# Windowed k-nearest graph convolution followed by a depthwise inverted-residual block

A Trainium2 kernel in raw Bass, and a series of changes to it. Each change is traced through the code, then its result is given.

The kernel is written engine by engine, and every engine walks the same sequence of images, each cut into 32 slots, with part of an extra image before the first and after the last. In a slot each step handles one pair of 8×8 windows, the pairs staggered from step to step: scores on the tensor engine, top-8 indices on the vector engine, a one-hot gather by matmul, a Gelu on the scalar engine and a maximum on the vector engine. Between these steps, tables such as `W1_AT` and `W2_AT` schedule "misc" jobs, which rotate through three PSUM banks counted by `misc_ready` and `misc_evac`. The second half of the block works on strips of 16 rows: expansion, nine depthwise taps, projection, the residual addition by accumulating DMA from the pool queue, and the store from the sync queue. Explicit semaphore counts, computed from image, slot and strip numbers, order all accesses across engines.

## The inputs

The reference program's inputs, by name, type and shape:

~~~text
x: float32 [16, 96, 64, 64]
L0_conv_fc1_w: float32 [96, 96]
L0_conv_fc1_b: float32 [96]
L0_conv_fc1_s: float32 [96]
L0_conv_fc1_t: float32 [96]
L0_conv_ew: float32 [192, 192]
L0_conv_eb: float32 [192]
L0_conv_es: float32 [192]
L0_conv_et: float32 [192]
L0_conv_fc2_w: float32 [96, 192]
L0_conv_fc2_b: float32 [96]
L0_conv_fc2_s: float32 [96]
L0_conv_fc2_t: float32 [96]
L1_conv_w1: float32 [576, 96]
L1_conv_g1: float32 [576]
L1_conv_b1: float32 [576]
L1_conv_m1: float32 [576]
L1_conv_v1: float32 [576]
L1_conv_wd: float32 [576, 1, 3, 3]
L1_conv_gd: float32 [576]
L1_conv_bd: float32 [576]
L1_conv_md: float32 [576]
L1_conv_vd: float32 [576]
L1_conv_w2: float32 [96, 576]
L1_conv_g2: float32 [96]
L1_conv_b2: float32 [96]
L1_conv_m2: float32 [96]
L1_conv_v2: float32 [96]
~~~

## The kernel

This version passes the check below. Parts that the changes do not touch are left out, as marked.

~~~python
import concourse.bass as bass
from concourse import mybir
from contextlib import ExitStack
B, C, H, W = 16, 96, 64, 64
WS = 8
NODES = WS * WS
O = 2 * C
KN = 8
HID = 576
FULL, HALF = HID // 128, HID % 128
PAIRS = (H // WS) * (W // WS) // 2
CHUNKS = H // WS
PPC = PAIRS // CHUNKS
CW = WS * W
STRIP = 16
STRIPS = H // STRIP
SLOTS = PAIRS // STRIPS
TAPS = 9
MISC = 3
PADW = W + 2
ONE128 = 128
NPAIRS, NSTRIPS = B * PAIRS, B * STRIPS
def valid(v, n):
    return not isinstance(v, int) or 0 <= v < n
FC1_AT = {5: (0, 7), 6: (1, 0), 13: (1, 1), 14: (1, 2), 21: (1, 3), 22: (1, 4), 29: (1, 5), 30: (1, 6)}
SSQ_AT = {2: (0, 5), 3: (0, 6), 6: (0, 7), 10: (1, 0), 18: (1, 1), 19: (1, 2), 22: (1, 3), 26: (1, 4)}
FC1_FIRST = {16: (1, 0), 17: (1, 1), 19: (1, 2), 20: (1, 3), 22: (1, 4), 29: (1, 5), 30: (1, 6)}
SSQ_FIRST = {17: (1, 0), 18: (1, 1), 20: (1, 2), 22: (1, 3), 26: (1, 4)}
NORMS_AT = 7
INV_AT = {8: 0}
ROWS_AT = 9
XN_AT = {11: 0, 12: 1, 13: 2, 14: 3}
W1_AT = {-1: [(0, 0), (0, 1), (0, 2)], 0: [(1, 0)], 1: [(1, 1), (1, 2)], 2: [(2, 0), (2, 1), (2, 2)],
         3: [(3, 0), (3, 1), (3, 2)], 4: [(4, 0), (4, 2)]}
KEEP_AT = {-2: (0, 1), 2: (2, 3)}
UPPER_AT, LOWER_AT = {2: FULL}, {5: FULL}
TAP0_AT = {}
TAP0_LATE = {0: [0], 1: [1], 3: [2], 4: [3], 5: [4]}
RELU2_AT = {6: [0], 7: [1], 10: [2, 4], 11: [3]}
W2_AT = {12: 0, 14: 1, 15: 2, 16: 3}
TAP_COUNTS = [3, 4, 4, 4, 5, 5, 5, 4, 2]
PRODUCT_AT = {0: 0, 1: 1, 6: 2, 7: 3}
SUM_AT = {5: (0,), 6: (1,), 9: (2,), 10: (3,)}
SELF_AT = {2: 'self_half', 3: 'self_full', 4: 'self_half', 5: 'self_full'}
ORDER = ('ssq', 'fc1', 'inv', 'self_full', 'self_half', 'fc2', 'w1', 'w2')
ADD_AT = {o + 1: q for o, q in W2_AT.items() if q % 2 == 1}
STORE_AT = {o + 2: q for o, q in W2_AT.items() if q % 2 == 1}
FIRST = [(g, k) for k in range(1, TAPS - 1) for g in (0, 1)]
SECOND = [(2, 1), (3, 1), (2, 2), (3, 2), (4, 1), (2, 3), (3, 3), (4, 2), (2, 4), (4, 3), (3, 4), (2, 5), (4, 4), (3, 5),
          (2, 6), (4, 5), (3, 6), (2, 7), (4, 6), (3, 7), (4, 7), (4, 8)]
TAP_AT = {2 + n: (FIRST + SECOND)[sum(TAP_COUNTS[:n]):sum(TAP_COUNTS[:n + 1])]
          for n in range(len(TAP_COUNTS))}
def w1_slot(gr, m):
    return next(o for o, parts in W1_AT.items() if (gr, m) in parts)
def w1_last(t, gr):
    return (gr, 2 if t == 0 else 1 if gr < FULL else 0)
def due_in(table, b, p):
    found = []
    for o in sorted(table, reverse=True):
        if (p - o) % SLOTS == 0:
            k = (p - o) // SLOTS - 2
            if valid(STRIPS * b + k, NSTRIPS):
                found.append((o, k % STRIPS, STRIPS * b + k, table[o]))
    return found
def misc_jobs(b, p):
    jobs = []
    half = p // 16
    bi = b + half
    c0 = 4 if half == 0 else 0
    q = p % 16
    first = isinstance(b, int) and b < 0
    for kind, table in (("ssq", SSQ_FIRST if first else SSQ_AT), ("fc1", FC1_FIRST if first else FC1_AT)):
        if p in table:
            ahead, c = table[p]
            if valid(b + ahead, B):
                jobs.append((kind, b + ahead, c))
    if q in INV_AT and valid(bi, B):
        jobs.append(("inv", bi, c0 + INV_AT[q]))
    if p % SLOTS in SELF_AT and valid(b, B):
        jobs.append((SELF_AT[p % SLOTS], b, p // PPC))
    if p % 4 == 1:
        bc, c = (b, (p - 5) // 4) if p >= 5 else (b - 1, CHUNKS - 1)
        if valid(bc, B):
            jobs.append(("fc2", bc, c))
    for _, t, s, fours in due_in(W2_AT, b, p):
        jobs.append(("w2", t, s, fours))
    for _, t, s, parts in due_in(W1_AT, b, p):
        jobs += [("w1", t, s, part) for part in parts if part[1] < 2 or t == 0]
    jobs.sort(key=lambda job: ORDER.index(job[0]))
    return jobs
PART_STARTS = (0.25, 0.5, 0.75)
def part_of(jobs, part):
    return [k for k in range(len(jobs)) if sum(k >= f * len(jobs) for f in PART_STARTS) == part]
def jobs_in(b, upto=PAIRS):
    return sum(len(misc_jobs(b, p)) for p in range(16 if b < 0 else 0, upto))
PER_IMAGE = jobs_in(1)
BEFORE = {-1: 0, 0: jobs_in(-1)}
# ... lines 98 to 101 left out
def jobs_before(b):
    return BEFORE[b] if isinstance(b, int) else BEFORE[1] + (b - 1) * PER_IMAGE
def job_at(b, p, kind, which):
    n = 0
    for pp in range(16 if isinstance(b, int) and b < 0 else 0, PAIRS):
        for j in misc_jobs(b, pp):
            n += 1
            if pp == p and j[0] == kind and j[-1] == which:
                return jobs_before(b) + n
    raise AssertionError((b, p, kind, which))
def bank_of(b, p, k):
    if not isinstance(b, int):
        b = 1
    return (jobs_in(b, p) + k) % MISC
def bank_free(b, p, k):
    if not isinstance(b, int):
        b = 1
    i = jobs_in(b, p) + k
    if i >= MISC:
        return MISC
    backs = []
    for n in [] if b < 0 else [jobs_in(0), jobs_in(1)] if b == 1 else [jobs_in(b - 1)]:
        backs += [i + n - j for j in range(n) if j % MISC == i % MISC][-1:]
    return min(backs, default=i + 1)
def when(b, p, ago):
    p -= ago
    return (b, p) if p >= 0 else (b - 1, p + PAIRS)
def tap_number(s, g, k):
    return s * len(FIRST + SECOND) + (FIRST + SECOND).index((g, k)) + 1
def last_tap(s, g):
    return tap_number(s, g, TAPS - 2 if g < FULL else TAPS - 1)
def sums_of(g, start, n):
    return slice(g * STRIP * W + start, g * STRIP * W + start + n)
def due(count):
    return not isinstance(count, int) or count > 0
def build(nc, x, p97, p128, rows97, consts, consts128, consts16, out):
    f32, f16, u32 = mybir.dt.float32, mybir.dt.float16, mybir.dt.uint32
    ALU, ACT, AX = mybir.AluOpType, mybir.ActivationFunctionType, mybir.AxisListType
    ctx = ExitStack()
    with ctx:
        def sb(name, shape, dt=f32):
            return ctx.enter_context(nc.sbuf_tensor(name, shape, dt))
        def pb(name, shape):
            return ctx.enter_context(nc.psum_tensor(name, shape, f32))
        def sem(name):
            return ctx.enter_context(nc.semaphore(name))
# ... lines 148 to 162 left out
        def col97(k):
            return w97[0:C, k:k + 1]
# ... lines 165 to 179 left out
        LK = c16[:, 256:256 + KN * 128].rearrange("p (k m) -> p k m", k=KN)
# ... lines 181 to 190 left out
        rows_dram = nc.dram_tensor("rows_dram", [2, 4 * CW], f32, kind="Internal").ap()
# ... lines 192 to 196 left out
        VU = sb("VU", [128, 2, 2, O])
        MV = sb("MV", [128, 2, 2, KN * NODES])
# ... lines 199 to 206 left out
        acc = sb("acc", [128, 2, (2 * FULL + 1) * STRIP * W // 2])
        tapped = sb("tapped", [128, FULL, STRIP * W])
        res = sb("res", [C, 2, CW])
        pmisc = [pb(f"pmisc{k}", [128, 512]) for k in range(MISC)]
        pscore = pb("pscore", [128, 512])
        pfeat = pb("pfeat", [128, 512])
        pvu = pb("pvu", [128, 512])
        pone = pvu[:, :].rearrange("p (k n) -> p k n", k=KN)
        pg = [pb(f"pg{k}", [128, 512]) for k in range(2)]
        w97_load, param_load, consts_ready, bn_sqrt_in, bn_sqrt_out = (sem(n) for n in (
            "w97_load", "param_load", "consts_ready", "bn_sqrt_in", "bn_sqrt_out"))
        dve_setup, act_setup = sem("dve_setup"), sem("act_setup")
        xin_load = [sem(f"xin_load{k}") for k in range(2)]
        x1_sum = [sem(f"x1_sum{k}") for k in range(4)]
        out_sum = [sem(f"out_sum{k}") for k in range(2)]
        store_done = [sem(f"store_done{k}") for k in range(2)]
        misc_ready, misc_evac = sem("misc_ready"), sem("misc_evac")
        ysq_ready, pool_step, inv_ready, rows_stored, rows_loaded, xn_ready = (sem(n) for n in (
            "ysq_ready", "pool_step", "inv_ready", "rows_stored", "rows_loaded", "xn_ready"))
        xs_ready = sem("xs_ready")
# ... lines 227 to 232 left out
        kept, kept_half = sem("kept"), sem("kept_half")
        product_done = sem("product_done")
        tap_sum = [sem(f"tap_sum{k}") for k in range(FULL)]
        sp_passed, pool_passed, dve_passed = sem("sp_passed"), sem("pool_passed"), sem("dve_passed")
        hid_ready, tap0_done, tap_done, relu_done = (sem(n) for n in (
            "hid_ready", "tap0_done", "tap_done", "relu_done"))
        block = ctx.enter_context(nc.Block())
        def image_loop(eng, image, tail):
            image(-1, 16, PAIRS)
            image(0, 0, PAIRS)
            with eng.Fori(1, B - 2, 2) as b:
                image(b, 0, PAIRS)
                image(b + 1, 0, PAIRS)
            image(B - 1, 0, PAIRS)
            image(B, 0, tail)
        @block.sync
        def _(sp):
            xv = x.rearrange("b c row col -> b c (row col)")
            ov = out.rearrange("b c row col -> b c (row col)")
            def load_half(b, h):
                sp.dma_start(xin[:, h, :], xv[b, :, h * 4 * CW:(h + 1) * 4 * CW]).then_inc(xin_load[h], 16)
            sp.dma_start(w97[:, :], p97).then_inc(w97_load, 16)
            load_half(0, 0)
            sp.dma_start(w128[:, :], p128).then_inc(param_load, 16)
            sp.dma_start(r97[:, :], rows97).then_inc(param_load, 16)
            sp.dma_start(cst[:, :], consts).then_inc(param_load, 16)
            sp.dma_start(eye128[:, :], consts128).then_inc(param_load, 16)
            sp.dma_start(c16f[:, :], consts16).then_inc(param_load, 16)
            load_half(0, 1)
            def broadcast_norms(b, p, bi, h):
# ... lines 263 to 272 left out
                rows = invb[:, :, :].rearrange("p c n -> p (c n)")
                sp.dma_start(rows[0:C, :], rows_dram[0:1, :].to_broadcast([C, 4 * CW])).then_inc(rows_loaded, 16)
                sp.dma_start(rows[C:C + 1, :], rows_dram[1:2, :]).then_inc(rows_loaded, 16)
            def image(b, p0, p1):
                for p in range(p0, p1):
                    h = 1 if p < 16 else 0
                    if p % 16 == ROWS_AT and valid(b if h else b + 1, B):
                        broadcast_norms(b, p, b if h else b + 1, h)
                    if p in (1, 8) and valid(b, B) and valid(b + 1, B):
                        h = p // 8
                        if due(count := CHUNKS * b + 4 * h + 4):
                            sp.wait_ge(ysq_ready, count)
                        sp.sem_inc(sp_passed, 1)
                        load_half(b + 1, h)
                    for o, t, s, gr in due_in(UPPER_AT, b, p):
                        if due(count := last_tap(s - 1, gr)):
                            sp.wait_ge(tap_done, count)
                        sp.sem_inc(sp_passed, 1)
                        if t == 0:
                            sp.dma_start(hpad[0:64, gr, 0, 1:W + 1], zrow[0:64, :]).then_inc(kept_half, 16)
                        else:
                            sp.dma_start(hpad[0:64, gr, 0:2, :], hpad[64:128, gr, 8:10, :]).then_inc(kept_half, 16)
                    for o, t, s, gr in due_in(LOWER_AT, b, p):
                        fb, fp = when(b, p, o - w1_slot(gr, 0))
                        sp.wait_ge(misc_evac, job_at(fb, fp, "w1", (gr, 0)))
                        sp.sem_inc(sp_passed, 1)
                        sp.dma_start(hpad[64:128, gr, 0:2, :], hpad[0:64, gr, 8:10, :]).then_inc(kept_half, 16)
                    for o, t, s, q in due_in(STORE_AT, b, p):
                        sp.wait_ge(out_sum[q // 2], 16 * (s + 1))
                        sp.sem_inc(sp_passed, 1)
                        c = 2 * t + q // 2
                        bs = b if p - o >= 2 * SLOTS else b - 1
                        sp.dma_start(ov[bs, :, c * CW:(c + 1) * CW], res[:, q // 2, :]).then_inc(
                            store_done[q // 2], 16)
            image_loop(sp, image, TAIL)
            for k in range(2):
                sp.wait_ge(store_done[k], 16 * NSTRIPS)
        @block.gpsimd
        def _(pool):
            pool.wait_ge(consts_ready, 2)
            xv = x.rearrange("b c row col -> b c (row col)")
            x1v = x1[:, :, :].rearrange("c row col -> c (row col)")
            def add_input(b, p, bc, c):
                pool.wait_ge(misc_evac, job_at(b, p, "fc2", c))
                pool.sem_inc(pool_passed, 1)
                nc.gpsimd.dma_start(x1v[:, c * CW:(c + 1) * CW], xv[bc, :, c * CW:(c + 1) * CW],
                                    accum_op=ALU.add).then_inc(x1_sum[c % 4], 16)
            def keep(t, s, gr):
                if due(count := last_tap(s - 1, gr)):
                    pool.wait_ge(tap_done, count)
                pool.sem_inc(pool_passed, 1)
                if due(count := FULL * (s - 1) + gr + 1):
                    pool.wait_ge(product_done, count)
                pool.sem_inc(pool_passed, 1)
                if t == 0:
                    nc.gpsimd.tensor_copy(hpad[:, gr, 0, 1:W + 1], zrow[:, :]).then_inc(kept, 1)
                else:
                    nc.gpsimd.tensor_copy(hpad[:, gr, 0:2, :], hpad[:, gr, STRIP:STRIP + 2, :]).then_inc(kept, 1)
            def add_product(t, s, gr):
                pool.wait_ge(product_done, FULL * s + gr + 1)
                pool.sem_inc(pool_passed, 1)
                pool.wait_ge(tap_done, last_tap(s, gr))
                pool.sem_inc(pool_passed, 1)
                nc.gpsimd.dma_start(acc[:, t % 2, sums_of(gr, 0, STRIP * W)], tapped[:, gr, :],
                                    accum_op=ALU.add).then_inc(tap_sum[gr], 16)
            def add_x1(b, p, o, t, s, q):
                fb, fp = when(b, p, 1)
                pool.wait_ge(misc_evac, job_at(fb, fp, "w2", q))
                pool.sem_inc(pool_passed, 1)
                c = 2 * t + q // 2
                nc.gpsimd.dma_start(res[:, q // 2, :], x1v[:, c * CW:(c + 1) * CW],
                                    accum_op=ALU.add).then_inc(out_sum[q // 2], 16)
            def inverse_norms(b, p, bi, h):
                n = 2 * bi + h
                fb, fp = when(b, p, 1)
                if due(count := job_at(fb, fp, "ssq", 4 * h + 3)):
                    pool.wait_ge(misc_evac, count)
                if due(count := 32 * n):
                    pool.wait_ge(rows_loaded, count)
                pool.sem_inc(pool_passed, 1)
                inv = norms[:, 0, :]
                nc.gpsimd.tensor_scalar(clamped[:, :], ssq[:, :], 1e-24, None, ALU.max).then_inc(pool_step, 1)
                pool.wait_ge(pool_step, 4 * n + 1)
                nc.gpsimd.tensor_tensor(inv, clamped[:, :], expo[:, 0:1].to_broadcast([128, 4 * PPC]),
                                        ALU.pow).then_inc(pool_step, 1)
                pool.wait_ge(pool_step, 4 * n + 2)
                nc.gpsimd.tensor_tensor(sqn[:, 0, :], ssq[:, :], inv, ALU.mult).then_inc(pool_step, 1)
                pool.wait_ge(pool_step, 4 * n + 3)
                nc.gpsimd.tensor_tensor(sqn[:, 1, :], sqn[:, 0, :], inv, ALU.mult).then_inc(pool_step, 1)
                pool.wait_ge(pool_step, 4 * n + 4)
                pool.sem_inc(pool_passed, 1)
                nc.gpsimd.tensor_scalar(norms[:, 1, :], sqn[:, 1, :], -0.5, None, ALU.mult).then_inc(inv_ready, 1)
            def stationary_copy(bi, c):
                pool.wait_ge(xn_ready, CHUNKS * bi + c + 1)
                if due(count := PPC * (CHUNKS * bi + c - 3)):
                    pool.wait_ge(score_ready, count)
                pool.sem_inc(pool_passed, 1)
                nc.gpsimd.tensor_copy(xs[0:C, c % 4, :], xn[0:C, c % 4, :]).then_inc(xs_ready, 1)
            def image(b, p0, p1):
                for p in range(p0, p1):
                    h = 1 if p < 16 else 0
                    bi = b if h else b + 1
                    if p % 16 == NORMS_AT and valid(bi, B):
                        inverse_norms(b, p, bi, h)
                    for o, t, s, groups in due_in(KEEP_AT, b, p):
                        for gr in groups:
                            keep(t, s, gr)
                    for o, t, s, groups in due_in(SUM_AT, b, p):
                        for gr in groups:
                            add_product(t, s, gr)
                    for o, t, s, q in due_in(ADD_AT, b, p):
                        add_x1(b, p, o, t, s, q)
                    if p % 16 in XN_AT and valid(bi, B):
                        stationary_copy(bi, 4 * h + XN_AT[p % 16])
                    if p % 4 == 1:
                        bc, c = (b, (p - 5) // 4) if p >= 5 else (b - 1, CHUNKS - 1)
                        if valid(bc, B):
                            add_input(b, p, bc, c)
            image_loop(pool, image, TAIL)
        @block.tensor
        def _(pe):
            def shared_job(b, p, k, job):
                n = jobs_before(b) + jobs_in(b if isinstance(b, int) else 1, p) + k
                if due(count := n - bank_free(b, p, k) + 1):
                    pe.wait_ge(misc_evac, count)
                ps = pmisc[bank_of(b, p, k)]
                kind = job[0]
                if kind == "fc1":
                    bi, c = job[1:]
                    if c % 4 == 0:
                        if due(count := 16 * (bi + 1)):
                            pe.wait_ge(xin_load[c // 4], count)
                    last = nc.tensor.matmul(ps[0:C, :], fc1T, xin[:, c // 4, (c % 4) * CW:(c % 4 + 1) * CW],
                                            start=True, stop=True)
                elif kind == "ssq":
                    bi, c = job[1:]
                    if due(count := CHUNKS * bi + c + 1):
                        pe.wait_ge(ysq_ready, count)
                    for j in range(PPC):
                        last = nc.tensor.matmul(ps[:, j:j + 1], ysq[:, c % 2, j * 128:(j + 1) * 128], ones[:, :],
                                                start=True, stop=True)
                elif kind == "inv":
                    bi, c = job[1:]
                    pe.wait_ge(inv_ready, 2 * bi + c // 4 + 1)
                    last = nc.tensor.matmul(ps[0:8 * PPC, 0:128], norms[:, :, :].rearrange("p k j -> p (k j)"),
                                            eye128[:, :], start=True, stop=True)
                elif kind == "fc2":
                    bc, c = job[1:]
                    if due(count := CHUNKS * bc + c + 1):
                        pe.wait_ge(chunk_ready, count)
                    hc = hid[:, c % 2]
                    pw = ps[0:C, :].rearrange("p (q win n) -> p q win n", q=PPC, win=2)
# ... lines 425 to 439 left out
                elif kind == "w1":
                    t, s, (gr, m) = job[1:]
                    if gr == 0 and m == 0:
                        for c in range(2 * t + 1 if t else 0, min(2 * t + 2, CHUNKS - 1) + 1):
                            pe.wait_ge(x1_sum[c % 4], 8 * (s - t) + 16 * (c // 4 + 1))
                    top = STRIP * t + 1
                    if m == 2:
# ... lines 447 to 458 left out
                else:
                    t, s, q = job[1:]
                    par = t % 2
                    if q == 0:
                        if due(count := 5 * (s + 1)):
                            pe.wait_ge(relu_done, count)
                    for gr in range(FULL):
                        nc.tensor.matmul(ps[0:C, 0:4 * W], w2T[:, gr, :], acc[:, par, sums_of(gr, q * 4 * W, 4 * W)],
                                         start=(gr == 0), stop=False)
                    last = nc.tensor.matmul(ps[0:C, 0:4 * W], w2T[:, FULL + q // 2, :],
                                            acc[:, par, sums_of(FULL, (q % 2) * 4 * W, 4 * W)],
                                            start=False, stop=True)
                last.then_inc(misc_ready, 1)
            def pair(p):
                p %= PAIRS
                return p // PPC, (p % PPC) * 128
            def scores(b, P, p):
                c, o = pair(p)
                if o == 0:
                    if due(count := CHUNKS * b + p // PPC + 1):
                        pe.wait_ge(xs_ready, count)
                if due(count := P):
                    pe.wait_ge(idx_ready, count)
                S = pscore[:, 0:NODES]
                for w in range(2):
                    at = slice(o + 64 * w, o + 64 * w + 64)
                    nc.tensor.matmul(S[64 * w:64 * w + 64, :], xs[:, c % 4, at], xn[:, c % 4, at], start=True, stop=False)
                for w in range(2):
                    last = nc.tensor.matmul(S[64 * w:64 * w + 64, :], Imask, negI, start=False, stop=True)
                last.then_inc(score_ready, 1)
            def feature_transpose(P, p):
                if due(count := P + 1):
                    pe.wait_ge(feat_ready, count)
                if due(count := P):
                    pe.wait_ge(featT_evac, count)
                nc.tensor.matmul(pfeat[:, 0:NODES], feat[:, p % 2, :], I2,
                                 start=True, stop=True).then_inc(featT_ready, 1)
            def expand(P, p):
                if due(count := P + 1):
                    pe.wait_ge(featT_evac, count)
                if due(count := P):
                    pe.wait_ge(vu_evac, count)
                for k in range(KN):
                    last = nc.tensor.matmul(pone[:, k, :], LK[:, k, :], featT[:, p % 2, :], start=True, stop=True)
                last.then_inc(onehot_in, 1)
            def values(P, p):
                c, o = pair(p)
                if due(count := P + 1):
                    pe.wait_ge(onehot_ready, count)
                for w in range(2):
                    nodes = y[:, c, o + NODES * w:o + NODES * (w + 1)]
                    for k in range(2):
                        h = 64 * (w ^ k)
                        last = nc.tensor.matmul(pvu[h:h + 64, O * w:O * (w + 1)], nodes, wVU[:, k, :], start=True,
                                                stop=True)
                last.then_inc(vu_ready, 1)
            def gather(P, p, part):
                n = 3 * P + part
                if due(count := n - 1):
                    pe.wait_ge(gelu_done, count)
                ps = pg[(3 * p + part) % 2]
                r = p % 2
# ... lines 521 to 523 left out
                else:
                    for w in range(2):
                        last = nc.tensor.matmul(ps[64 * w:64 * w + 64, :], VU[:, r, w, ONE128:O], cols[w],
                                                start=True, stop=True)
                last.then_inc(gather_ready, 1)
            pe.wait_ge(consts_ready, 1)
            def image(b, p0, p1):
                for p in range(p0, p1):
                    P = PAIRS * b + p
                    if isinstance(b, int) and b == -1 and p == 16 + NORMS_AT:
                        pe.wait_ge(consts_ready, 2)
                    jobs = misc_jobs(b, p)
                    if valid(P + 3, NPAIRS):
                        scores(b, P + 3, p + 3)
                    if valid(P, NPAIRS):
                        if due(count := P + 1):
                            pe.wait_ge(onehot_ready, count)
                        if due(count := P + 1):
                            pe.wait_ge(vu_evac, count)
                        gather(P, p, 0)
                    if valid(P + 2, NPAIRS):
                        feature_transpose(P + 2, p + 2)
                    for k in part_of(jobs, 0):
                        shared_job(b, p, k, jobs[k])
                    if valid(P + 1, NPAIRS):
                        expand(P + 1, p + 1)
                    if valid(P, NPAIRS):
                        gather(P, p, 1)
                    for k in part_of(jobs, 1):
                        shared_job(b, p, k, jobs[k])
                    for k in part_of(jobs, 2) + part_of(jobs, 3):
                        shared_job(b, p, k, jobs[k])
                    if valid(P + 1, NPAIRS):
                        values(P + 1, p + 1)
                    if valid(P, NPAIRS):
                        gather(P, p, 2)
            image_loop(pe, image, TAIL)
        @block.scalar
        def _(act):
            def shared_evac(b, p, k, job):
                n = jobs_before(b) + jobs_in(b if isinstance(b, int) else 1, p) + k
                ps = pmisc[bank_of(b, p, k)]
                kind = job[0]
                act.wait_ge(misc_ready, n + 1)
                if kind == "fc1":
                    bi, c = job[1:]
# ... lines 570 to 586 left out
                elif kind == "inv":
                    bi, c = job[1:]
                    if due(count := 16 * (2 * bi + c // 4)):
                        act.wait_ge(rows_stored, count)
                    nc.scalar.activation(norm_rows[:, :], ps[0:8 * PPC, 0:128], ACT.Copy).then_inc(misc_evac, 1)
                elif kind == "self_full" or kind == "self_half":
                    bi, c = job[1:]
# ... lines 594 to 608 left out
                elif kind == "w1":
# ... lines 610 to 632 left out
                    else:
                        act.wait_ge(kept_half, 32 * s + 16)
                        nc.scalar.activation(hpad[64:128, gr, 9, 1:W + 1], zrow[64:128, :], ACT.Copy)
                        for h, n in ((0, 8), (64, 7)):
                            last = nc.scalar.activation(
                                hpad[h:h + 64, gr, 2:2 + n, 1:W + 1],
                                ps[h:h + 64, 0:n * W].rearrange("p (row col) -> p row col", col=W),
                                ACT.Relu, bias=sh[h:h + 64, :], scale=sc[h:h + 64, :])
                        last.then_inc(misc_evac, 1)
                else:
                    t, s, q = job[1:]
                    cc = q // 2
                    if q % 2 == 0:
                        if due(count := 16 * s):
                            act.wait_ge(store_done[cc], count)
                    nc.scalar.activation(res[:, cc, (q % 2) * 4 * W:(q % 2 + 1) * 4 * W], ps[0:C, 0:4 * W],
                                         ACT.Identity, bias=sc2[:, 1:2]).then_inc(misc_evac, 1)
            def featT_copy(P, p):
                act.wait_ge(featT_ready, P + 1)
                if due(count := P - 1):
                    act.wait_ge(onehot_in, count)
                nc.scalar.activation(featT[:, p % 2, :], pfeat[:, 0:NODES], ACT.Copy).then_inc(featT_evac, 1)
            def feature_square(P, p):
                act.wait_ge(a_ready, P + 1)
                nc.scalar.activation(feat[:, p % 2, 2 * KN:4 * KN], feat[:, p % 2, 0:2 * KN], ACT.Square).then_inc(feat_ready, 1)
            def onehot(P, p):
# ... lines 659 to 661 left out
                for w in range(2):
                    h = 64 * w
                    last = nc.scalar.activation(MV[h:h + 64, p % 2, w, :].rearrange("p (n k) -> p n k", k=KN),
                                                pone[h:h + 64, :, :].rearrange("p k n -> p n k"), ACT.Relu,
                                                bias=nbias[h:h + 64, :], scale=1.0)
                last.then_inc(onehot_ready, 1)
            def vu_copy(P, p):
                act.wait_ge(vu_ready, P + 1)
                r = p % 2
                nc.scalar.activation(VU[:, r, :, :], pvu[:, 0:2 * O].rearrange("p (win o) -> p win o", win=2),
                                     ACT.Copy).then_inc(vu_evac, 1)
            def gelu(P, p, part):
                act.wait_ge(gather_ready, 3 * P + part + 1)
                if part == 0:
                    if due(count := P - 1):
                        act.wait_ge(hid_ready, count)
                nc.scalar.activation(g[:, p % 2, part, :, :],
                                     pg[(3 * p + part) % 2][:, :].rearrange("p (n k) -> p n k", k=KN),
                                     ACT.Gelu).then_inc(gelu_done, 1)
            def tap0(b, p, o, t, s, gr):
                if gr < FULL:
                    act.wait_ge(kept, FULL * s + gr + 1)
                else:
                    act.wait_ge(kept_half, 32 * s + 32)
# ... lines 686 to 690 left out
            def tap_product(b, p, s, gr):
                if due(count := 16 * s):
                    act.wait_ge(tap_sum[gr], count)
                nc.scalar.activation(tapped[:, gr, :].rearrange("p (row col) -> p row col", col=W),
                                     hpad[:, gr, 2:2 + STRIP, 2:2 + W], ACT.Copy,
                                     scale=wd[:, gr, TAPS - 1:TAPS]).then_inc(product_done, 1)
            def relu2(s, par, gr):
                if gr < FULL:
                    act.wait_ge(tap_sum[gr], 16 * (s + 1))
                else:
                    act.wait_ge(tap_done, last_tap(s, gr))
                n = STRIP * W if gr < FULL else STRIP * W // 2
                nc.scalar.activation(acc[:, par, sums_of(gr, 0, n)], acc[:, par, sums_of(gr, 0, n)], ACT.Relu,
                                     bias=shd[:, gr:gr + 1], scale=scd[:, gr:gr + 1]).then_inc(relu_done, 1)
            act.wait_ge(bn_sqrt_in, 4)
            nc.scalar.activation(v2_row, v2_row, ACT.Sqrt).then_inc(bn_sqrt_out, 1)
            nc.scalar.activation(bn[:, 0:2, :], bn[:, 0:2, :], ACT.Sqrt).then_inc(bn_sqrt_out, 1)
            nc.scalar.activation(tmp2[:, 0:1], tmp2[:, 0:1], ACT.Sqrt).then_inc(bn_sqrt_out, 1)
            act.wait_ge(consts_ready, 1)
            def image(b, p0, p1):
                for p in range(p0, p1):
                    P = PAIRS * b + p
                    if isinstance(b, int) and b == -1 and p == 16 + NORMS_AT:
                        act.wait_ge(consts_ready, 2)
                    jobs = misc_jobs(b, p)
                    h = 1 if p < 16 else 0
                    bi = b if h else b + 1
                    if valid(P, NPAIRS):
                        gelu(P, p, 0)
                    if valid(P + 2, NPAIRS):
                        featT_copy(P + 2, p + 2)
                    for k in part_of(jobs, 0):
                        shared_evac(b, p, k, jobs[k])
                    for o, t, s, groups in due_in(TAP0_AT, b, p):
                        for gr in groups:
                            tap0(b, p, o, t, s, gr)
                    if valid(P + 1, NPAIRS):
                        onehot(P + 1, p + 1)
                    if valid(P, NPAIRS):
                        gelu(P, p, 1)
                    for k in part_of(jobs, 1):
                        shared_evac(b, p, k, jobs[k])
                    for k in part_of(jobs, 2) + part_of(jobs, 3):
                        shared_evac(b, p, k, jobs[k])
                    if valid(P + 1, NPAIRS):
                        vu_copy(P + 1, p + 1)
                    if valid(P + 3, NPAIRS):
                        feature_square(P + 3, p + 3)
                    if valid(P, NPAIRS):
                        gelu(P, p, 2)
                    for o, t, s, groups in due_in(TAP0_LATE, b, p):
                        for gr in groups:
                            tap0(b, p, o, t, s, gr)
                    for _, t, s, gr in due_in(PRODUCT_AT, b, p):
                        tap_product(b, p, s, gr)
                    for _, t, s, groups in due_in(RELU2_AT, b, p):
                        for gr in groups:
                            relu2(s, t % 2, gr)
            image_loop(act, image, TAIL)
        @block.vector
        def _(dve):
            steps = [0]
            def step(ins):
                steps[0] += 1
                ins.then_inc(dve_setup, 1)
                dve.wait_ge(dve_setup, steps[0])
            nc.vector.memset(ones[:, :], 1.0)
            nc.vector.memset(y[C:C + 1, :, :], 1.0)
            nc.vector.memset(xs[C:C + 1, :, :], 1.0)
            dve.wait_ge(w97_load, 16)
            for k, v in ((0, V97), (1, V97 + 3)):
                step(nc.vector.tensor_tensor(l0sc[:, k:k + 1], col97(v), col97(v + 1), ALU.mult))
                step(nc.vector.tensor_tensor(l0sc[:, k:k + 1], l0sc[:, k:k + 1], col97(v + 2), ALU.add))
            dve.sem_inc(consts_ready, 1)
            nc.vector.memset(hpad[:, :, :, 0:1], 0.0)
            nc.vector.memset(hpad[:, :, :, W + 1:PADW], 0.0)
            nc.vector.memset(zrow[:, :], 0.0)
            nc.vector.memset(feat[:, :, :], 0.0)
            nc.vector.memset(expo[:, :], -0.5)
            dve.wait_ge(param_load, 80)
            EPS = 1e-5
            nc.vector.tensor_scalar(bn[:, 0, :], bnp[:, 3, :], EPS, None, ALU.add).then_inc(bn_sqrt_in, 1)
            nc.vector.tensor_scalar(bn[:, 1, :], bnp[:, 7, :], EPS, None, ALU.add).then_inc(bn_sqrt_in, 1)
            nc.vector.tensor_scalar(tmp2[:, 0:1], col97(V97 + 9), EPS, None, ALU.add).then_inc(bn_sqrt_in, 1)
            nc.vector.tensor_scalar(v2_row, v2_row, EPS, None, ALU.add).then_inc(bn_sqrt_in, 1)
            step(nc.vector.tensor_copy(c16[:, :], c16f[:, :]))
            for r in range(2):
                for w in range(2):
# ... lines 779 to 787 left out
            step(nc.vector.tensor_tensor(wVU[C:C + 1, 1, :], wVU[C:C + 1, 1, :],
                                         w97[C:C + 1, 0:O], ALU.add))
            dve.wait_ge(bn_sqrt_out, 3)
            step(nc.vector.reciprocal(bn[:, 0:2, :], bn[:, 0:2, :]))
            step(nc.vector.reciprocal(tmp2[:, 0:1], tmp2[:, 0:1]))
# ... lines 793 to 801 left out
            step(nc.vector.tensor_tensor(sc2[:, 1:2], col97(V97 + 8), sc2[:, 0:1], ALU.mult))
            nc.vector.tensor_tensor(sc2[:, 1:2], col97(V97 + 7), sc2[:, 1:2], ALU.subtract).then_inc(consts_ready, 1)
            def largest(P, p):
                if due(count := P + 1):
                    dve.wait_ge(score_ready, count)
                dve.sem_inc(dve_passed, 1)
                nc.vector.max(top8[:, p % 2, :], pscore[:, 0:NODES]).then_inc(top8_ready, 1)
            def indices(P, p):
                r = p % 2
                if due(count := P + 1):
                    dve.wait_ge(top8_ready, count)
                dve.sem_inc(dve_passed, 1)
                nc.vector.max_index(idx[:, r, :], top8[:, r, :], pscore[:, 0:NODES]).then_inc(idx_ready, 1)
            def feature_a(P, p):
                r = p % 2
                if due(count := P + 1):
                    dve.wait_ge(idx_ready, count)
                if due(count := P - 1):
                    dve.wait_ge(featT_ready, count)
                nc.vector.scalar_tensor_tensor(out=feat[:, r, 0:2 * KN].rearrange("p (win k) -> p win k", win=2),
                                               in0=idx[:, r, :].unsqueeze(1).to_broadcast([128, 2, KN]),
                                               scalar=-32.0, in1=maskw, op0=ALU.add, op1=ALU.mult).then_inc(a_ready, 1)
            def normalise(b, p, bi, c):
                dve.wait_ge(rows_loaded, 32 * (2 * bi + c // 4 + 1))
                if due(count := PPC * (CHUNKS * bi + c - 3)):
                    dve.wait_ge(score_ready, count)
                if due(count := CHUNKS * bi + c - 3):
                    dve.wait_ge(xs_ready, count)
                nc.vector.tensor_tensor(xn[:, c % 4, :], y[:, c, :], invb[:, c % 4, :], ALU.mult).then_inc(xn_ready, 1)
            def maxima(P, p):
                c, j, r = (p % PAIRS) // PPC, p % PPC, p % 2
                if due(count := 3 * P + 3):
                    dve.wait_ge(gelu_done, count)
                nc.vector.tensor_reduce(hid[:, c % 2, j, :, :], g[:, r], op=ALU.max, axis=AX.X).then_inc(hid_ready, 1)
            def join_self(b, p, bc, c):
                if due(count := PAIRS * bc + PPC * (c + 1)):
                    dve.wait_ge(hid_ready, count)
                fb, fp = when(b, p, 3 if c % 2 else 1)
                dve.wait_ge(misc_evac, job_at(fb, fp, "self_full", c))
                dve.sem_inc(dve_passed, 1)
                nc.vector.tensor_tensor(hid[:, c % 2], hid[:, c % 2], gself[:, c % 2], ALU.max).then_inc(chunk_ready, 1)
            def tap(s, sp_, gr, k):
                dy, dx = k // 3, k % 3
                n = STRIP if gr < FULL else STRIP // 2
                src = hpad[:, gr, dy:dy + n, dx:dx + W]
                dst = acc[:, sp_, sums_of(gr, 0, n * W)].rearrange("p (row col) -> p row col", col=W)
                wk = wd[:, gr, k:k + 1]
                if k == 1:
                    dve.wait_ge(tap0_done, 5 * s + gr + 1)
                else:
                    dve.wait_ge(tap_done, tap_number(s, gr, k - 1))
                nc.vector.scalar_tensor_tensor(out=dst, in0=src, scalar=wk, in1=dst, op0=ALU.mult,
                                               op1=ALU.add).then_inc(tap_done, 1)
            def image(b, p0, p1):
                for p in range(p0, p1):
                    P = PAIRS * b + p
                    taps = [(s, t % 2, gr, k) for _, t, s, entries in due_in(TAP_AT, b, p) for gr, k in entries]
                    new = valid(P + 3, NPAIRS)
                    h = 1 if p < 16 else 0
                    bi = b if h else b + 1
                    last = min(len(taps) - 1, 4) if p % PPC == 0 else 4
                    for a in taps[0:2]:
                        tap(*a)
                    if new:
                        largest(P + 3, p + 3)
                    if p % 16 in XN_AT and valid(bi, B):
                        normalise(b, p, bi, 4 * h + XN_AT[p % 16])
                    for a in taps[2:3]:
                        tap(*a)
                    if new:
                        indices(P + 3, p + 3)
                    for a in taps[3:last]:
                        tap(*a)
                    if new:
                        feature_a(P + 3, p + 3)
                    if valid(P - 1, NPAIRS):
                        maxima(P - 1, p - 1)
                    for a in taps[last:]:
                        tap(*a)
                    if p % PPC == 0:
                        bc, c = (b, p // PPC - 1) if p else (b - 1, CHUNKS - 1)
                        if valid(bc, B):
                            join_self(b, p, bc, c)
            image_loop(dve, image, TAIL)
TAIL = SLOTS + max(STORE_AT) + 1
P97 = C + HID + 12
P128 = 12 * C + 45 + 40
CF = 81 + NODES
C16 = 256 + KN * 128
def kernel(**inputs):
# ... lines 892 to 895 left out
    def l0(n):
        return f["L0_conv_" + n]
    def l1(n):
        return f["L1_conv_" + n]
    def grouped(v):
        v = v.reshape(HID, -1)
        full = v[:FULL * 128].reshape(FULL, 128, -1).transpose(1, 0, 2)
        half = np.concatenate([v[FULL * 128:]] * 2, 0)[:, None, :]
        return np.concatenate([full, half], 1)
# ... lines 905 to 949 left out
    args = [nc.dram_tensor(f"in_{n}_dram", a.shape, mybir.dt.from_np(a.dtype), kind="ExternalInput").ap()
            for n, a in arrays.items()]
    out = nc.dram_tensor("out_0_dram", f["x"].shape, mybir.dt.float32, kind="ExternalOutput").ap()
# ... lines 953 to 956 left out
~~~

## The check

Each version is built for the chip and then run in the instruction-level simulator with its race detector on. The run must end, and the outputs must be finite and agree with the reference within bounds. A version can fail by a data race (a PSUM bank conflict among them), a semaphore race, a deadlock, NaN or inf, wrong values, a read of memory that it has not written, or a refusal by the build. The simulator fills memory that was never written with NaN and refuses most reads of bytes that still belong to an earlier tile.

## Change 1, to the kernel above

~~~diff
--- before.py
+++ after.py
@@ -24,8 +24,9 @@
     return not isinstance(v, int) or 0 <= v < n
 FC1_AT = {5: (0, 7), 6: (1, 0), 13: (1, 1), 14: (1, 2), 21: (1, 3), 22: (1, 4), 29: (1, 5), 30: (1, 6)}
 SSQ_AT = {2: (0, 5), 3: (0, 6), 6: (0, 7), 10: (1, 0), 18: (1, 1), 19: (1, 2), 22: (1, 3), 26: (1, 4)}
-FC1_FIRST = {16: (1, 0), 17: (1, 1), 19: (1, 2), 20: (1, 3), 22: (1, 4), 29: (1, 5), 30: (1, 6)}
-SSQ_FIRST = {17: (1, 0), 18: (1, 1), 20: (1, 2), 22: (1, 3), 26: (1, 4)}
+FC1_FIRST = {16: (1, 0), 17: (1, 1), 18: (1, 2), 19: (1, 3), 22: (1, 4), 29: (1, 5), 30: (1, 6)}
+SSQ_FIRST = {18: (1, 0), 19: (1, 1), 21: (1, 2), 22: (1, 3), 26: (1, 4)}
+ROOTS_AT = 22
 NORMS_AT = 7
 INV_AT = {8: 0}
 ROWS_AT = 9
@@ -37,14 +38,14 @@
 TAP0_AT = {}
 TAP0_LATE = {0: [0], 1: [1], 3: [2], 4: [3], 5: [4]}
 RELU2_AT = {6: [0], 7: [1], 10: [2, 4], 11: [3]}
-W2_AT = {12: 0, 14: 1, 15: 2, 16: 3}
+W2_AT = {12: 0, 15: 1}
 TAP_COUNTS = [3, 4, 4, 4, 5, 5, 5, 4, 2]
 PRODUCT_AT = {0: 0, 1: 1, 6: 2, 7: 3}
 SUM_AT = {5: (0,), 6: (1,), 9: (2,), 10: (3,)}
 SELF_AT = {2: 'self_half', 3: 'self_full', 4: 'self_half', 5: 'self_full'}
 ORDER = ('ssq', 'fc1', 'inv', 'self_full', 'self_half', 'fc2', 'w1', 'w2')
-ADD_AT = {o + 1: q for o, q in W2_AT.items() if q % 2 == 1}
-STORE_AT = {o + 2: q for o, q in W2_AT.items() if q % 2 == 1}
+ADD_AT = {o + 1: q for o, q in W2_AT.items() if q == 1}
+STORE_AT = {o + 2: q for o, q in W2_AT.items() if q == 1}
 FIRST = [(g, k) for k in range(1, TAPS - 1) for g in (0, 1)]
 SECOND = [(2, 1), (3, 1), (2, 2), (3, 2), (4, 1), (2, 3), (3, 3), (4, 2), (2, 4), (4, 3), (3, 4), (2, 5), (4, 4), (3, 5),
           (2, 6), (4, 5), (3, 6), (2, 7), (4, 6), (3, 7), (4, 7), (4, 8)]
@@ -213,8 +214,8 @@
         pvu = pb("pvu", [128, 512])
         pone = pvu[:, :].rearrange("p (k n) -> p k n", k=KN)
         pg = [pb(f"pg{k}", [128, 512]) for k in range(2)]
-        w97_load, param_load, consts_ready, bn_sqrt_in, bn_sqrt_out = (sem(n) for n in (
-            "w97_load", "param_load", "consts_ready", "bn_sqrt_in", "bn_sqrt_out"))
+        w97_load, param_load, consts_ready, expo_ready, bn_sqrt_in, bn_sqrt_out = (sem(n) for n in (
+            "w97_load", "param_load", "consts_ready", "expo_ready", "bn_sqrt_in", "bn_sqrt_out"))
         dve_setup, act_setup = sem("dve_setup"), sem("act_setup")
         xin_load = [sem(f"xin_load{k}") for k in range(2)]
         x1_sum = [sem(f"x1_sum{k}") for k in range(4)]
@@ -239,11 +240,8 @@
         block = ctx.enter_context(nc.Block())
         def image_loop(eng, image, tail):
             image(-1, 16, PAIRS)
-            image(0, 0, PAIRS)
-            with eng.Fori(1, B - 2, 2) as b:
+            for b in range(B):
                 image(b, 0, PAIRS)
-                image(b + 1, 0, PAIRS)
-            image(B - 1, 0, PAIRS)
             image(B, 0, tail)
         @block.sync
         def _(sp):
@@ -309,7 +307,7 @@
                 sp.wait_ge(store_done[k], 16 * NSTRIPS)
         @block.gpsimd
         def _(pool):
-            pool.wait_ge(consts_ready, 2)
+            pool.wait_ge(expo_ready, 1)
             xv = x.rearrange("b c row col -> b c (row col)")
             x1v = x1[:, :, :].rearrange("c row col -> c (row col)")
             def add_input(b, p, bc, c):
@@ -374,6 +372,8 @@
                     bi = b if h else b + 1
                     if p % 16 == NORMS_AT and valid(bi, B):
                         inverse_norms(b, p, bi, h)
+                    if isinstance(b, int) and b == -1 and p == 16 + ROWS_AT:
+                        pool.wait_ge(consts_ready, 2)
                     for o, t, s, groups in due_in(KEEP_AT, b, p):
                         for gr in groups:
                             keep(t, s, gr)
@@ -531,6 +531,8 @@
                 for p in range(p0, p1):
                     P = PAIRS * b + p
                     if isinstance(b, int) and b == -1 and p == 16 + NORMS_AT:
+                        pe.wait_ge(param_load, 80)
+                    if isinstance(b, int) and b == -1 and p == 16 + ROWS_AT + 1:
                         pe.wait_ge(consts_ready, 2)
                     jobs = misc_jobs(b, p)
                     if valid(P + 3, NPAIRS):
@@ -702,15 +704,18 @@
                 n = STRIP * W if gr < FULL else STRIP * W // 2
                 nc.scalar.activation(acc[:, par, sums_of(gr, 0, n)], acc[:, par, sums_of(gr, 0, n)], ACT.Relu,
                                      bias=shd[:, gr:gr + 1], scale=scd[:, gr:gr + 1]).then_inc(relu_done, 1)
-            act.wait_ge(bn_sqrt_in, 4)
-            nc.scalar.activation(v2_row, v2_row, ACT.Sqrt).then_inc(bn_sqrt_out, 1)
-            nc.scalar.activation(bn[:, 0:2, :], bn[:, 0:2, :], ACT.Sqrt).then_inc(bn_sqrt_out, 1)
-            nc.scalar.activation(tmp2[:, 0:1], tmp2[:, 0:1], ACT.Sqrt).then_inc(bn_sqrt_out, 1)
+            def roots():
+                act.wait_ge(bn_sqrt_in, 4)
+                nc.scalar.activation(v2_row, v2_row, ACT.Sqrt).then_inc(bn_sqrt_out, 1)
+                nc.scalar.activation(bn[:, 0:2, :], bn[:, 0:2, :], ACT.Sqrt).then_inc(bn_sqrt_out, 1)
+                nc.scalar.activation(tmp2[:, 0:1], tmp2[:, 0:1], ACT.Sqrt).then_inc(bn_sqrt_out, 1)
             act.wait_ge(consts_ready, 1)
             def image(b, p0, p1):
                 for p in range(p0, p1):
                     P = PAIRS * b + p
-                    if isinstance(b, int) and b == -1 and p == 16 + NORMS_AT:
+                    if isinstance(b, int) and b == -1 and p == ROOTS_AT:
+                        roots()
+                    if isinstance(b, int) and b == -1 and p == 16 + ROWS_AT:
                         act.wait_ge(consts_ready, 2)
                     jobs = misc_jobs(b, p)
                     h = 1 if p < 16 else 0
@@ -766,7 +771,7 @@
             nc.vector.memset(hpad[:, :, :, W + 1:PADW], 0.0)
             nc.vector.memset(zrow[:, :], 0.0)
             nc.vector.memset(feat[:, :, :], 0.0)
-            nc.vector.memset(expo[:, :], -0.5)
+            nc.vector.memset(expo[:, :], -0.5).then_inc(expo_ready, 1)
             dve.wait_ge(param_load, 80)
             EPS = 1e-5
             nc.vector.tensor_scalar(bn[:, 0, :], bnp[:, 3, :], EPS, None, ALU.add).then_inc(bn_sqrt_in, 1)
@@ -859,7 +864,7 @@
                     new = valid(P + 3, NPAIRS)
                     h = 1 if p < 16 else 0
                     bi = b if h else b + 1
-                    last = min(len(taps) - 1, 4) if p % PPC == 0 else 4
+                    last = max(3, min(len(taps) - 1, 4)) if p % PPC == 0 else 4
                     for a in taps[0:2]:
                         tap(*a)
                     if new:
~~~

The change moves the start-up waits, roots and first-image jobs, unrolls the image loop, and reduces `W2_AT` to entries for quarters 0 and 1 and `ADD_AT` and `STORE_AT` to quarter 1. Two things are to be checked: whether `misc_jobs` still issues "w2" jobs for all four quarters of every strip, and whether `store_done[1]` receives every increment that the scalar engine and the final `sp.wait_ge` expect.

`W2_AT = {12: 0, 15: 1}` has two entries, and `misc_jobs` adds one job per entry with `jobs.append(("w2", t, s, fours))`. Each job covers four of a strip's 16 rows. A strip thus gets "w2" jobs for `q` 0 and 1 only; quarters 2 and 3 have neither matmul nor evacuation.

On the scalar engine `cc = q // 2` is 0 for both jobs, so its wait always names `store_done[0]`. `STORE_AT` becomes `{17: 1}`, so the store reads half 0 of `res`, writes chunk `2 * t` and adds 16 to `store_done[q // 2]`, again index 0. Over 64 strips `store_done[0]` reaches 64 × 16 = 1024 and the strips keep moving, while `store_done[1]` stays at 0.

After its images the sync engine runs `sp.wait_ge(store_done[k], 16 * NSTRIPS)`. `k` 0 passes; `k` 1 needs 1024 and has 0. The sync engine never leaves the block, and the other four wait for it at the block's end. Chunks `2 * t + 1` of `out` are also unwritten, but this wait comes before any comparison.

Verdict: it deadlocks.

Result: the version deadlocked.

~~~text
DeadlockException: Deadlock detected!
simulate(): machine quiescent with 5 timeline(s) still parked — deadlock:
  Core 0: SP is stuck at I-53645 (UnconditionalBranch, just after kernel.py:303): store_done1 (Sem117) is 0 and must be >= 1024. Nothing found on this core adds to it.
  Core 0: ACT is stuck at I-53651 (EventSemaphore, just after kernel.py:650): barrier_Pool_Activation_PE_DVE_SP_release (Sem97) is 0 and must be >= 1. PL I-53660 (EventSemaphore) would add 4, but comes 1 instruction after I-53659, where PL is stuck.
  Core 0: DVE is stuck at I-53655 (EventSemaphore, just after kernel.py:858): barrier_Pool_Activation_PE_DVE_SP_release (Sem97) is 0 and must be >= 1. PL I-53660 (EventSemaphore) would add 4, but comes 1 instruction after I-53659, where PL is stuck.
[cut]
~~~

## Change 2, to the kernel above

~~~diff
--- before.py
+++ after.py
@@ -24,8 +24,9 @@
     return not isinstance(v, int) or 0 <= v < n
 FC1_AT = {5: (0, 7), 6: (1, 0), 13: (1, 1), 14: (1, 2), 21: (1, 3), 22: (1, 4), 29: (1, 5), 30: (1, 6)}
 SSQ_AT = {2: (0, 5), 3: (0, 6), 6: (0, 7), 10: (1, 0), 18: (1, 1), 19: (1, 2), 22: (1, 3), 26: (1, 4)}
-FC1_FIRST = {16: (1, 0), 17: (1, 1), 19: (1, 2), 20: (1, 3), 22: (1, 4), 29: (1, 5), 30: (1, 6)}
-SSQ_FIRST = {17: (1, 0), 18: (1, 1), 20: (1, 2), 22: (1, 3), 26: (1, 4)}
+FC1_FIRST = {16: (1, 0), 17: (1, 1), 18: (1, 2), 19: (1, 3), 22: (1, 4), 29: (1, 5), 30: (1, 6)}
+SSQ_FIRST = {18: (1, 0), 19: (1, 1), 21: (1, 2), 22: (1, 3), 26: (1, 4)}
+ROOTS_AT = 22
 NORMS_AT = 7
 INV_AT = {8: 0}
 ROWS_AT = 9
@@ -213,8 +214,8 @@
         pvu = pb("pvu", [128, 512])
         pone = pvu[:, :].rearrange("p (k n) -> p k n", k=KN)
         pg = [pb(f"pg{k}", [128, 512]) for k in range(2)]
-        w97_load, param_load, consts_ready, bn_sqrt_in, bn_sqrt_out = (sem(n) for n in (
-            "w97_load", "param_load", "consts_ready", "bn_sqrt_in", "bn_sqrt_out"))
+        w97_load, param_load, consts_ready, expo_ready, bn_sqrt_in, bn_sqrt_out = (sem(n) for n in (
+            "w97_load", "param_load", "consts_ready", "expo_ready", "bn_sqrt_in", "bn_sqrt_out"))
         dve_setup, act_setup = sem("dve_setup"), sem("act_setup")
         xin_load = [sem(f"xin_load{k}") for k in range(2)]
         x1_sum = [sem(f"x1_sum{k}") for k in range(4)]
@@ -239,11 +240,8 @@
         block = ctx.enter_context(nc.Block())
         def image_loop(eng, image, tail):
             image(-1, 16, PAIRS)
-            image(0, 0, PAIRS)
-            with eng.Fori(1, B - 2, 2) as b:
+            for b in range(B):
                 image(b, 0, PAIRS)
-                image(b + 1, 0, PAIRS)
-            image(B - 1, 0, PAIRS)
             image(B, 0, tail)
         @block.sync
         def _(sp):
@@ -309,7 +307,7 @@
                 sp.wait_ge(store_done[k], 16 * NSTRIPS)
         @block.gpsimd
         def _(pool):
-            pool.wait_ge(consts_ready, 2)
+            pool.wait_ge(expo_ready, 1)
             xv = x.rearrange("b c row col -> b c (row col)")
             x1v = x1[:, :, :].rearrange("c row col -> c (row col)")
             def add_input(b, p, bc, c):
@@ -374,6 +372,8 @@
                     bi = b if h else b + 1
                     if p % 16 == NORMS_AT and valid(bi, B):
                         inverse_norms(b, p, bi, h)
+                    if isinstance(b, int) and b == -1 and p == 16 + ROWS_AT:
+                        pool.wait_ge(consts_ready, 2)
                     for o, t, s, groups in due_in(KEEP_AT, b, p):
                         for gr in groups:
                             keep(t, s, gr)
@@ -531,6 +531,8 @@
                 for p in range(p0, p1):
                     P = PAIRS * b + p
                     if isinstance(b, int) and b == -1 and p == 16 + NORMS_AT:
+                        pe.wait_ge(param_load, 80)
+                    if isinstance(b, int) and b == -1 and p == 16 + ROWS_AT + 1:
                         pe.wait_ge(consts_ready, 2)
                     jobs = misc_jobs(b, p)
                     if valid(P + 3, NPAIRS):
@@ -702,15 +704,18 @@
                 n = STRIP * W if gr < FULL else STRIP * W // 2
                 nc.scalar.activation(acc[:, par, sums_of(gr, 0, n)], acc[:, par, sums_of(gr, 0, n)], ACT.Relu,
                                      bias=shd[:, gr:gr + 1], scale=scd[:, gr:gr + 1]).then_inc(relu_done, 1)
-            act.wait_ge(bn_sqrt_in, 4)
-            nc.scalar.activation(v2_row, v2_row, ACT.Sqrt).then_inc(bn_sqrt_out, 1)
-            nc.scalar.activation(bn[:, 0:2, :], bn[:, 0:2, :], ACT.Sqrt).then_inc(bn_sqrt_out, 1)
-            nc.scalar.activation(tmp2[:, 0:1], tmp2[:, 0:1], ACT.Sqrt).then_inc(bn_sqrt_out, 1)
+            def roots():
+                act.wait_ge(bn_sqrt_in, 4)
+                nc.scalar.activation(v2_row, v2_row, ACT.Sqrt).then_inc(bn_sqrt_out, 1)
+                nc.scalar.activation(bn[:, 0:2, :], bn[:, 0:2, :], ACT.Sqrt).then_inc(bn_sqrt_out, 1)
+                nc.scalar.activation(tmp2[:, 0:1], tmp2[:, 0:1], ACT.Sqrt).then_inc(bn_sqrt_out, 1)
             act.wait_ge(consts_ready, 1)
             def image(b, p0, p1):
                 for p in range(p0, p1):
                     P = PAIRS * b + p
-                    if isinstance(b, int) and b == -1 and p == 16 + NORMS_AT:
+                    if isinstance(b, int) and b == -1 and p == ROOTS_AT:
+                        roots()
+                    if isinstance(b, int) and b == -1 and p == 16 + ROWS_AT:
                         act.wait_ge(consts_ready, 2)
                     jobs = misc_jobs(b, p)
                     h = 1 if p < 16 else 0
@@ -766,7 +771,7 @@
             nc.vector.memset(hpad[:, :, :, W + 1:PADW], 0.0)
             nc.vector.memset(zrow[:, :], 0.0)
             nc.vector.memset(feat[:, :, :], 0.0)
-            nc.vector.memset(expo[:, :], -0.5)
+            nc.vector.memset(expo[:, :], -0.5).then_inc(expo_ready, 1)
             dve.wait_ge(param_load, 80)
             EPS = 1e-5
             nc.vector.tensor_scalar(bn[:, 0, :], bnp[:, 3, :], EPS, None, ALU.add).then_inc(bn_sqrt_in, 1)
@@ -859,7 +864,7 @@
                     new = valid(P + 3, NPAIRS)
                     h = 1 if p < 16 else 0
                     bi = b if h else b + 1
-                    last = min(len(taps) - 1, 4) if p % PPC == 0 else 4
+                    last = max(3, min(len(taps) - 1, 4)) if p % PPC == 0 else 4
                     for a in taps[0:2]:
                         tap(*a)
                     if new:
~~~

The change moves the square roots and constant waits into the first slots, adds `expo_ready`, reschedules the first image's "fc1" and "ssq" jobs, and unrolls the image loop. Two things are to be checked: whether everything each engine reads before its later `consts_ready` wait is already written, and whether the new `SSQ_FIRST` slots agree with the `job_at` lookup in `inverse_norms` and the two-slot reuse of `ysq`.

The pool engine starts on `expo_ready`, raised by the memset of `expo`. Before its `consts_ready` wait it runs only `inverse_norms` at slot 23, which reads `expo` and `ssq`, the latter behind `misc_evac`. The tensor and scalar waits move from slot 23 to 26 and 25. Jobs before slot 23 remain "fc1" 0–4 and "ssq" 0–3; only "inv" at 24 newly precedes the wait. It reads `norms` behind `inv_ready` and `eye128` behind `param_load` 80, five DMAs of 16, and its evacuation is a plain copy. `roots()` needs `bn_sqrt_in`, which the vector engine raises before waiting on `bn_sqrt_out`, so neither blocks the other.

`inverse_norms` looks up "ssq" 3 in slot 22, and `SSQ_FIRST` has `22: (1, 3)`. `ysq` is indexed by `c % 2`. `ORDER` puts "ssq" before "fc1", so "ssq" 0 precedes "fc1" 2 in slot 18 and "ssq" 1 precedes "fc1" 3 in slot 19; "ssq" 2, 3, 4 (21, 22, 26) precede "fc1" 4, 5, 6 (22, 29, 30). Each evacuation waits `misc_ready` at `n + 1`, so every read of a `ysq` slot ends before the chunk that refills it is evacuated.

Verdict: it passes the check.

Result: the version passed the check.

## Change 3, on top of change 2

~~~diff
--- before.py
+++ after.py
@@ -44,8 +44,8 @@
 SUM_AT = {5: (0,), 6: (1,), 9: (2,), 10: (3,)}
 SELF_AT = {2: 'self_half', 3: 'self_full', 4: 'self_half', 5: 'self_full'}
 ORDER = ('ssq', 'fc1', 'inv', 'self_full', 'self_half', 'fc2', 'w1', 'w2')
-ADD_AT = {o + 1: q for o, q in W2_AT.items() if q % 2 == 1}
-STORE_AT = {o + 2: q for o, q in W2_AT.items() if q % 2 == 1}
+ADD_AT = {o + 1: q for o, q in W2_AT.items() if q == 1}
+STORE_AT = {o + 2: q for o, q in W2_AT.items() if q == 1}
 FIRST = [(g, k) for k in range(1, TAPS - 1) for g in (0, 1)]
 SECOND = [(2, 1), (3, 1), (2, 2), (3, 2), (4, 1), (2, 3), (3, 3), (4, 2), (2, 4), (4, 3), (3, 4), (2, 5), (4, 4), (3, 5),
           (2, 6), (4, 5), (3, 6), (2, 7), (4, 6), (3, 7), (4, 7), (4, 8)]
~~~

The change builds `ADD_AT` and `STORE_AT` only from the `W2_AT` entry with `q == 1`, where every odd quarter was taken before. Two things are to be checked: whether both halves of `res` in every strip still get their `add_x1` and their store, and whether `store_done[1]` reaches the counts awaited in `shared_evac` and at the end of the sync block.

`W2_AT` still has four entries, so "w2" jobs run for `q` 0 to 3 and the scalar engine fills both halves of `res` through `cc = q // 2`. `ADD_AT` is now `{15: 1}` and `STORE_AT` is `{16: 1}`. With `q` 1, `add_x1` adds into `res[:, 0, :]` and raises `out_sum[0]`, and the store sends half 0 to chunk `2 * t`. Half 1 gets no addition and no store.

The store's increment, `store_done[q // 2]`, therefore always goes to index 0, and `store_done[1]` stays at 0. The evacuation of `q` 2 satisfies `q % 2 == 0` and waits on `store_done[1]` for `16 * s`. For strip 0 the count is 0 and `due` drops it. Strip 1 reaches `q` 2 in image 1, slot 7: (7 − 15) // 8 − 2 = −3, and 4 − 3 = 1. There the scalar engine needs 16 and has 0.

Its evacuations, `vu_copy` and Gelus stop, so `misc_evac`, `vu_evac` and `gelu_done` stop. The tensor engine then parks in slot 8, at the wait on `vu_evac` before `gather`, and the remaining engines starve. The sync block's final wait for 1024 is short too, but lies after all images.

Verdict: it deadlocks.

Result: the version deadlocked.

~~~text
DeadlockException: Deadlock detected!
simulate(): machine quiescent with 13 timeline(s) still parked — deadlock:
  Core 0: ACT is stuck at I-28248 (Activation, kernel.py:650): store_done1 (Sem117) is 0 and must be >= 16. Nothing found on this core adds to it.
  Core 0: SP is stuck at I-122 (EventSemaphore, just before kernel.py:265): misc_evac (Sem119) is 105 and must be >= 107. ACT I-28248 (Activation, kernel.py:650) would add 1, but ACT is stuck at it; 1478 more instructions would add to it.
  Core 0: PL is stuck at I-1261 (EventSemaphore, just before kernel.py:334): tap_done (Sem153) is 101 and must be >= 104. DVE I-44231 (TensorScalarPtr, kernel.py:858) would add 1, b
~~~

## Change 4, on top of change 2

~~~diff
--- before.py
+++ after.py
@@ -38,14 +38,14 @@
 TAP0_AT = {}
 TAP0_LATE = {0: [0], 1: [1], 3: [2], 4: [3], 5: [4]}
 RELU2_AT = {6: [0], 7: [1], 10: [2, 4], 11: [3]}
-W2_AT = {12: 0, 14: 1, 15: 2, 16: 3}
+W2_AT = {12: 0, 15: 1}
 TAP_COUNTS = [3, 4, 4, 4, 5, 5, 5, 4, 2]
 PRODUCT_AT = {0: 0, 1: 1, 6: 2, 7: 3}
 SUM_AT = {5: (0,), 6: (1,), 9: (2,), 10: (3,)}
 SELF_AT = {2: 'self_half', 3: 'self_full', 4: 'self_half', 5: 'self_full'}
 ORDER = ('ssq', 'fc1', 'inv', 'self_full', 'self_half', 'fc2', 'w1', 'w2')
-ADD_AT = {o + 1: q for o, q in W2_AT.items() if q % 2 == 1}
-STORE_AT = {o + 2: q for o, q in W2_AT.items() if q % 2 == 1}
+ADD_AT = {o + 1: q for o, q in W2_AT.items() if q == 1}
+STORE_AT = {o + 2: q for o, q in W2_AT.items() if q == 1}
 FIRST = [(g, k) for k in range(1, TAPS - 1) for g in (0, 1)]
 SECOND = [(2, 1), (3, 1), (2, 2), (3, 2), (4, 1), (2, 3), (3, 3), (4, 2), (2, 4), (4, 3), (3, 4), (2, 5), (4, 4), (3, 5),
           (2, 6), (4, 5), (3, 6), (2, 7), (4, 6), (3, 7), (4, 7), (4, 8)]
@@ -83,8 +83,8 @@
         bc, c = (b, (p - 5) // 4) if p >= 5 else (b - 1, CHUNKS - 1)
         if valid(bc, B):
             jobs.append(("fc2", bc, c))
-    for _, t, s, fours in due_in(W2_AT, b, p):
-        jobs.append(("w2", t, s, fours))
+    for _, t, s, q in due_in(W2_AT, b, p):
+        jobs += [("w2", t, s, q), ("w2", t, s, q + 2)]
     for _, t, s, parts in due_in(W1_AT, b, p):
         jobs += [("w1", t, s, part) for part in parts if part[1] < 2 or t == 0]
     jobs.sort(key=lambda job: ORDER.index(job[0]))
@@ -240,8 +240,11 @@
         block = ctx.enter_context(nc.Block())
         def image_loop(eng, image, tail):
             image(-1, 16, PAIRS)
-            for b in range(B):
+            image(0, 0, PAIRS)
+            with eng.Fori(1, B - 2, 2) as b:
                 image(b, 0, PAIRS)
+                image(b + 1, 0, PAIRS)
+            image(B - 1, 0, PAIRS)
             image(B, 0, tail)
         @block.sync
         def _(sp):
@@ -295,13 +298,14 @@
                         sp.wait_ge(misc_evac, job_at(fb, fp, "w1", (gr, 0)))
                         sp.sem_inc(sp_passed, 1)
                         sp.dma_start(hpad[64:128, gr, 0:2, :], hpad[0:64, gr, 8:10, :]).then_inc(kept_half, 16)
-                    for o, t, s, q in due_in(STORE_AT, b, p):
-                        sp.wait_ge(out_sum[q // 2], 16 * (s + 1))
-                        sp.sem_inc(sp_passed, 1)
-                        c = 2 * t + q // 2
-                        bs = b if p - o >= 2 * SLOTS else b - 1
-                        sp.dma_start(ov[bs, :, c * CW:(c + 1) * CW], res[:, q // 2, :]).then_inc(
-                            store_done[q // 2], 16)
+                    for o, t, s, _ in due_in(STORE_AT, b, p):
+                        for part in range(2):
+                            sp.wait_ge(out_sum[part], 16 * (s + 1))
+                            sp.sem_inc(sp_passed, 1)
+                            c = 2 * t + part
+                            bs = b if p - o >= 2 * SLOTS else b - 1
+                            sp.dma_start(ov[bs, :, c * CW:(c + 1) * CW], res[:, part, :]).then_inc(
+                                store_done[part], 16)
             image_loop(sp, image, TAIL)
             for k in range(2):
                 sp.wait_ge(store_done[k], 16 * NSTRIPS)
@@ -381,7 +385,8 @@
                         for gr in groups:
                             add_product(t, s, gr)
                     for o, t, s, q in due_in(ADD_AT, b, p):
-                        add_x1(b, p, o, t, s, q)
+                        for part in (q, q + 2):
+                            add_x1(b, p, o, t, s, part)
                     if p % 16 in XN_AT and valid(bi, B):
                         stationary_copy(bi, 4 * h + XN_AT[p % 16])
                     if p % 4 == 1:
@@ -465,8 +470,13 @@
                     for gr in range(FULL):
                         nc.tensor.matmul(ps[0:C, 0:4 * W], w2T[:, gr, :], acc[:, par, sums_of(gr, q * 4 * W, 4 * W)],
                                          start=(gr == 0), stop=False)
-                    last = nc.tensor.matmul(ps[0:C, 0:4 * W], w2T[:, FULL + q // 2, :],
-                                            acc[:, par, sums_of(FULL, (q % 2) * 4 * W, 4 * W)],
+                    if q < 2:
+                        return
+                    upper = pmisc[bank_of(b, p, k - 1)]
+                    half = sums_of(FULL, (q % 2) * 4 * W, 4 * W)
+                    nc.tensor.matmul(upper[0:C, 0:4 * W], w2T[0:64, FULL, :], acc[0:64, par, half],
+                                     start=False, stop=True).then_inc(misc_ready, 1)
+                    last = nc.tensor.matmul(ps[0:C, 0:4 * W], w2T[64:128, FULL + 1, :], acc[64:128, par, half],
                                             start=False, stop=True)
                 last.then_inc(misc_ready, 1)
             def pair(p):
~~~

The change issues "w2" quarters in pairs `q` and `q + 2`, finishes each pair with two 64-row matmuls, adds and stores both halves together, and restores the `Fori` loop. Two things are to be checked: whether the deferred `misc_ready` increments satisfy the scalar engine's waits in job order without a cycle, and whether `pmisc[bank_of(b, p, k - 1)]` still holds the partner's partial sums when `upper` is accumulated.

"w2" is last in `ORDER` and the sort is stable, so `q` and `q + 2` are the last two jobs of their slot. The first issues four matmuls and returns without an increment. The second issues four, then closes `upper` with one `misc_ready` increment and `ps` with another. By the Trainium skill's page "TensorE: Matmul & The Clock Gate", matmuls complete in program order, so the counts arrive in job order. Before its matmuls, this second job, `n`, needs `misc_evac` at `n - 2`, which covers jobs up to `n - 3` and not its partner `n - 1`. No cycle forms. While window pairs remain, both jobs fall in parts 2 and 3, with no other tensor work between.

With `MISC = 3`, jobs `n - 1` and `n` use different banks, and the partner's bank is next taken by job `n + 2`, by `n + 1` at the end of image 15, which has 86 jobs (`bank_free` gives 2), or by `n + 3` at the end of image 0, which now has 70 jobs. There image 1's first job takes the bank of job `n` itself; `bank_free` gives 1, so it waits for that job's evacuation. Each `pmisc` is 512 fp32, one bank, so the second job's `start=True` leaves the first sums intact and `start=False` adds to them. `q % 2` is equal within the pair, so `half` names the right columns for both. The add and store loops visit both halves, giving each `store_done` 16 per strip.

Verdict: it passes the check.

Result: the version passed the check.

## Change 5, on top of change 2

~~~diff
--- before.py
+++ after.py
@@ -240,8 +240,11 @@
         block = ctx.enter_context(nc.Block())
         def image_loop(eng, image, tail):
             image(-1, 16, PAIRS)
-            for b in range(B):
+            image(0, 0, PAIRS)
+            with eng.Fori(1, B - 2, 2) as b:
                 image(b, 0, PAIRS)
+                image(b + 1, 0, PAIRS)
+            image(B - 1, 0, PAIRS)
             image(B, 0, tail)
         @block.sync
         def _(sp):
~~~

The change replaces the unrolled Python loop over images with a `Fori` loop of two images per pass, with images 0 and `B - 1` outside it. Two things are to be checked: whether `jobs_before`, `bank_of` and `bank_free` give a symbolic `b` the same counts and banks as each image needs, and whether every semaphore count stays correct where image 0 meets the loop and the loop meets image `B - 1`.

`eng.Fori(1, B - 2, 2)` gives `b` = 1, 3, … 13, so `image(b)` and `image(b + 1)` cover images 1 to 14. Each has `PER_IMAGE` = 99 jobs: strips reach back to `4 * b - 4`, at least 0, and "fc1", "ssq" and "inv" reach ahead to image 15, so the symbolic `valid` never lets in an invalid one. `jobs_before` steps by 99. `bank_of` restarts at bank 0 in every image, and the preceding image has 69 jobs (image 0) or 99. Both are multiples of 3, so `bank_free` finds distance 3 in either case, which is the real reuse distance.

Where image 0 meets the loop, `join_self` at slot 0 looks back three slots to a symbolic `b - 1`, slot 29, and so counts as if image 0 had 99 jobs. The 30 it lacks all lie in slots up to 24, so the count measured back from the end of image 0 is exact. Buffer indices follow `p % 2`, `c % 4` and `(3 * p + part) % 2`; 32 pairs, 8 chunks and 96 gathers per image keep them aligned across every boundary. Image 15 uses integer `b`, with a predecessor of 99 jobs.

Verdict: it passes the check.

Result: the version passed the check.
